# A change to a kernel

A Trainium2 kernel in raw Bass. Each change is traced through the code before it is run; then its result is given, and at the end why.

## The inputs

From the reference program:

~~~python
kernel_name = 'mk_xattn_ffn_d1_seqx_r4_57d4df'
~~~

The reference program's inputs, by name, type and shape:

~~~text
x: float32 [16, 112, 256]
ctx_1024: float32 [16, 375, 256]
mask_BxS2_ik0: int32 [16, 375]
L0_xattn_Wq: float32 [256, 256]
L0_xattn_bq: float32 [256]
L0_xattn_Wk: float32 [256, 256]
L0_xattn_bk: float32 [256]
L0_xattn_Wv: float32 [256, 256]
L0_xattn_bv: float32 [256]
L0_xattn_Wo: float32 [256, 256]
L0_xattn_bo: float32 [256]
L0_ffn_router_w: float32 [256, 8]
L0_ffn_w1: float32 [8, 256, 512]
L0_ffn_w2: float32 [8, 512, 256]
~~~

## The kernel

This version passes the check below. Parts that the changes do not touch are left out, as marked.

~~~python
from contextlib import ExitStack
import concourse.bass as bass
from concourse import mybir
F32 = mybir.dt.float32
F32R = mybir.dt.float32r
I32 = mybir.dt.int32
ALU = mybir.AluOpType
ACT = mybir.ActivationFunctionType
AX = mybir.AxisListType
P = 128
B, S, D = 16, 112, 256
C = 375
CP = C + 1
H, DK = 16, 16
E, F = 8, 512
# ... lines 16 to 21 left out
T = B * S
NT = T // P
GB = 4
NG = B // GB
SG = GB * S
TG = 2 * P
NTG = T // TG
# ... lines 29 to 35 stand in the diff
LN_EPS = 1e-5
GATE_EPS = 1e-9
PARTS = 3
HALF = H // 2
R_MASK, R_MAX, ROWS = 96, 98, 100
RINGS = 3
VC = 32
MAGIC = 0x5f3759df
# ... lines 44 to 49 stand in the diff
        self.i, self.off = i, off
        self.par, self.turn, self.n = off % 2, i + off // 2, 2 * i + off
        self.ring, self.lap = off % RINGS, off // RINGS
    def after(self, k):
        return Batch(self.i, self.off + k)
def xattn_moe_kernel(nc, x_rows, x_tiles, ctx_t, mask, wq_t, wk_t, wv_t, wo_t, bq, bk, bv, bo,
                     router_w, w1, w2, out):
    ctx = ExitStack()
    with ctx:
        def sem(name):
            return ctx.enter_context(nc.semaphore(name))
        base = (nc.sbuf_base + 63) // 64 * 64
        cursor = {"at": base, "top": base}
        def sb(name, shape, dt=F32):
            size = 4
            for n in shape[1:]:
                size *= n
            off = cursor["at"]
            cursor["at"] += (size + 63) // 64 * 64
            cursor["top"] = max(cursor["top"], cursor["at"])
            return nc.alloc_sbuf_tensor_at(name, shape, dt, offset=off)
        ident = sb("ident", [P, P])
# ... lines 72 to 83 left out
        moments = sb("moments", [P, B, 2])
        std = sb("std", [P, B])
# ... lines 86 to 93 stand in the diff
        shared = cursor["at"]
# ... lines 95 to 112 left out
        qs = [sb(f"q_stack{p}", [P, HALF, 2 * S], F32R) for p in range(RINGS - 1)]
# ... lines 114 to 121 left out
        assert cursor["at"] <= pf_end, "the masks lie where the probabilities come"
# ... lines 123 to 130 stand in the diff
        xr = sb("x_rows_sb", [S, B, D])
# ... lines 132 to 136 left out
        qs.append(sb(f"q_stack{RINGS - 1}", [P, HALF, 2 * S], F32R))
        assert cursor["at"] <= xr_at + 4 * (B * D + KD * SG), "the last ring lies where x and the first q_hi were"
        cursor["at"] = queries_end
# ... lines 140 to 158 stand in the diff
        rph = sb("router_padded_hi", [P, KD, P], F32R)
        rpl = sb("router_padded_lo", [P, KD, P], F32R)
        logits_t = [sb(f"logits_t{p}", [E, TG]) for p in range(2)]
        zeros = sb("zeros", [P, D])
# ... lines 163 to 176 stand in the diff
        expert_of = sb("expert_of_step", [1, STEPS], I32)
        w_raw = w_raw0, (sb("w1_raw1", [P, KD, F]), sb("w2_raw1", [P, KF, D]))
        w1h, w1l, w2h, w2l = zip(expert_even, expert_buffers(1))
        assert cursor["top"] <= nc.sbuf_usable_end, (cursor, nc.sbuf_usable_end)
        ps = ctx.enter_context(nc.psum_tensor("ps", [P, 8, 512], F32))
        mask_scratch = nc.dram_tensor("mask_scratch", [B, 4, CP], F32).ap()
# ... lines 183 to 189 stand in the diff
        k_stacked = [sem(f"k_stacked{p}") for p in range(RINGS)]
        q_stacked = [sem(f"q_stacked{p}") for p in range(RINGS)]
        mx_stacked = [sem(f"mx_stacked{p}") for p in range(RINGS)]
        q_written = [sem(f"q_written{p}") for p in range(2)]
        bias_in, vo_bias_in, xr_first_in, xr_rest_in, x2_in, rw_in = (sem(n) for n in (
            "bias_in", "vo_bias_in", "xr_first_in", "xr_rest_in", "x2_in", "rw_in"))
        zeros_set, const_set, ident_set, filled = (sem(n) for n in (
            "zeros_set", "const_set", "ident_set", "filled"))
        wh_ready, wl_ready, rw_ready = (sem(n) for n in (
            "wh_ready", "wl_ready", "rw_ready"))
        ch_ready, cl_ready = (sem(n) for n in ("ch_ready", "cl_ready"))
        keep_in = [sem(f"keep_in{p}") for p in range(2)]
        mask_in, mask_pad, masked_set, mask_rows_ready, mask_written = (sem(n) for n in (
            "mask_in", "mask_pad", "masked_set", "mask_rows_ready", "mask_written"))
        kproj_done, kf_ready, kh_ready, kl_ready = (sem(n) for n in (
# ... lines 205 to 212 stand in the diff
            "ot_ready", "ott_done", "rsum_ready", "an_ready", "at_done"))
        th_ready, tl_ready = (sem(n) for n in (
            "th_ready", "tl_ready"))
        stats_ready, mom_ready, std_ready, rstd_ready, xn_ready = (sem(n) for n in (
            "stats_ready", "mom_ready", "std_ready", "rstd_ready", "xn_ready"))
        xt_done, xh_ready, xl_ready = (sem(n) for n in (
            "xt_done", "xh_ready", "xl_ready"))
        qproj_done, qf_ready, qh_ready, ql_ready = (sem(n) for n in (
            "qproj_done", "qf_ready", "qh_ready", "ql_ready"))
        xb_ready, oproj_done, resid_added, chain_step, xn2_ready = (sem(n) for n in (
            "xb_ready", "oproj_done", "resid_added", "chain_step", "xn2_ready"))
        ft_done, fh_ready, fl_ready, route_done = (sem(n) for n in (
            "ft_done", "fh_ready", "fl_ready", "route_done"))
        pads_set, padded, lt_ready, logits_done = (sem(n) for n in (
            "pads_set", "padded", "lt_ready", "logits_done"))
        logits_read, shifted_ready, gate_exp = (sem(n) for n in (
# ... lines 229 to 243 stand in the diff
        def early(b, n):
            return isinstance(b.n, int) and b.n < n
        def has(b):
            return not isinstance(b.n, int) or 0 <= b.n < B
        def is_step(t):
            return not isinstance(t.n, int) or 0 <= t.n < STEPS
        @block.sync
        def _(sp):
# ... lines 252 to 263 left out
            def stack_queries(b):
                if not early(b, RINGS):
                    sp.wait_ge(st_done, QUADS * (b.n - RINGS + 1))
                if b.n >= RINGS - 1:
                    sp.wait_ge(filled, N_FILLS)
                for a in range(2):
                    row = PARTS * DK * a
                    sp.dma_start(qs[b.ring][row:row + PARTS * DK, :, S * a:S * (a + 1)].bitcast(F32),
                                 q_scratch[a, :, :, S * b.n:S * (b.n + 1)]
                                 .rearrange("c (d q) n -> (c d) q n", q=HALF)).then_inc(q_stacked[b.ring], 16)
                sp.dma_start(ks[b.ring][R_MASK:ROWS, :, :].bitcast(F32),
                             mask_scratch[b.n:b.n + 1, :, :].rearrange("a p n -> p a n")
                             .to_broadcast([4, HALF, CP])).then_inc(q_stacked[b.ring], 16)
            def stack_keys(b):
                for c, src in enumerate((kh, kh, kl)):
                    if c != 1:
                        sp.wait_ge((kh_ready, kl_ready)[c // 2], b.n + 1)
                    for a in range(2):
                        row = DK * (PARTS * a + c)
# ... lines 283 to 292 stand in the diff
                    stack_keys(b.after(2))
# ... lines 294 to 299 left out
            def load_rows(group, done):
                sp.dma_start(xr[:, group, :], x_rows[group].rearrange("b s d -> s b d")).then_inc(done, 16)
            def load_weight(n, w):
                sp.dma_start(wraw[n], w.rearrange("k p n -> p k n")).then_inc(aw_in[n], 16)
            def write_queries(g):
                sp.wait_ge(qh_ready, g + 1)
                sp.wait_ge(ql_ready, g + 1)
                for c, src in enumerate((qh, ql, qh)):
                    for t in range(KD):
                        sp.dma_start(q_scratch[t, c, :, SG * g:SG * g + SG],
                                     src[g % 2][:, t, :].bitcast(F32)).then_inc(q_written[g % 2], 16)
            second = first.after(1)
# ... lines 312 to 330 left out
            sp.dma_start(bo_b[:, :], bo.to_broadcast([P, D])).then_inc(vo_bias_in, 16)
# ... lines 332 to 348 left out
            for p in range(2):
# ... lines 350 to 359 stand in the diff
            for rows_of, done in ((xn_rows, xn_written), (total, total_written)):
                sp.dma_start(rows_of[T:TP, :].rearrange("(p n) d -> p n d", n=2),
                             zeros[:, :].rearrange("p (a d) -> p a d", a=1).to_broadcast([P, 2, D])).then_inc(done, 16)
            def token_rows(rows_of, g):
                return rows_of[g * TG:(g + 1) * TG, :].rearrange("(n p) d -> p n d", p=P)
            for g in range(NTG):
                sp.wait_ge(resid_added, g + 1)
                sp.dma_start(token_rows(total, g), x2[:, 2 * g:2 * g + 2, :]).then_inc(total_written, 16)
            for g in range(NTG):
                sp.wait_ge(xn2_ready, g + 1)
                sp.dma_start(token_rows(xn_rows, g), xn2[:, 2 * g:2 * g + 2, :]).then_inc(xn_written, 16)
            sp.wait_ge(table_ready, 1)
            def load_w(t, part, w, low_ready, arrived):
# ... lines 373 to 375 left out
                sp.dma_start(w_raw[t.par][part][:, :, :], w[bass.ds(e, 1), :, :, :].rearrange("a k p n -> p (a k) n"))\
                    .then_inc(arrived[t.par], 16)
            def load_w1(t):
# ... lines 379 to 388 stand in the diff
                if is_step(t.after(1)):
                    load_w2(t.after(1))
            zeroth = Batch(0, 0)
# ... lines 392 to 400 stand in the diff
            sp.dma_start(out, total[0:T, :].rearrange("(n p) d -> n p d", p=P)).then_inc(out_written, 16)
            sp.wait_ge(out_written, 16)
        @block.gpsimd
        def _(pool):
# ... lines 405 to 409 left out
            pool.memset(ident[:, :], 0.0).then_inc(ident_set, 1)
            pool.wait_ge(ident_set, 1)
            pool.affine_select(out=ident[:, :], in_=ident[:, :], compare_op=ALU.not_equal, fill=1.0, base=0,
                               pattern=[[-1, P]], channel_multiplier=1).then_inc(ident_set, 1)
            pool.wait_ge(ident_set, 2)
            def ctx_low(b):
                pool.wait_ge(ch_ready, b.n + 1)
                pool.tensor_tensor(cl[b.par][:, :, :], c_raw[b.par][:, :, :], ch[b.par][:, :, :].bitcast(F32),
                                   ALU.subtract).then_inc(cl_ready, 1)
            def key_low(b):
                pool.wait_ge(kh_ready, b.n + 1)
                if not early(b, 1):
                    before = b.after(-1)
# ... lines 423 to 451 left out
            second = first.after(1)
# ... lines 453 to 465 left out
            query_low(3)
# ... lines 467 to 477 stand in the diff
                if has(b.after(3)):
# ... lines 479 to 486 left out
            pool.memset(zeros[:, :], 0.0).then_inc(tri_set, 1)
            pool.wait_ge(tri_set, 1)
            pool.affine_select(out=earlier[:, :], in_=ones[:, :].bitcast(F32), compare_op=ALU.is_gt, fill=0.0, base=0,
                               pattern=[[1, P]], channel_multiplier=-1).then_inc(tri_set, 1)
            pool.wait_ge(x2_in, 16)
            pool.wait_ge(vo_bias_in, 16)
            for g in range(NTG):
                pair = slice(2 * g, 2 * g + 2)
# ... lines 495 to 520 stand in the diff
                    pool.wait_ge(total_written, 16 * (NTG + 1))
                else:
                    pool.wait_ge(y_added, 16 * 2 * t.n)
# ... lines 524 to 533 stand in the diff
        def _(act):
# ... lines 535 to 537 left out
            def ctx_high(b):
                act.wait_ge(ctx_in[b.par], 32 * (b.turn + 1))
# ... lines 540 to 544 left out
            def key_high(b):
                act.wait_ge(kf_ready, 2 * (b.n + 1))
                if not early(b, 1):
                    before = b.after(-1)
                    act.wait_ge(k_stacked[before.ring], 96 * (before.lap + 1))
# ... lines 550 to 595 left out
            second = first.after(1)
# ... lines 597 to 623 left out
            def turn(b):
                after, before = b.after(1), b.after(-1)
# ... lines 626 to 664 left out
            def silu(t):
# ... lines 666 to 669 left out
                src = ps[:, 2 * t.par:2 * t.par + 2, :].rearrange("p a (b n) -> p (a b) n", b=2)
# ... lines 671 to 677 left out
            def step(t):
                if is_step(t.after(1)):
                    w1_high(t.after(1))
                    rows_high(t.after(1))
                if is_step(t):
                    silu(t)
                    w2_high(t)
# ... lines 685 to 699 left out
        def _(dve):
# ... lines 701 to 704 left out
            def keys(b, t):
                if t == 0:
                    dve.wait_ge(keep_in[b.par], 16 * (b.turn + 1))
# ... lines 708 to 710 left out
                dve.scalar_tensor_tensor(out=kf[:, t, :], in0=ps[:, BK_KV + t, 0:CP], scalar=bk_c[:, t:t + 1],
                                         in1=keep[b.par][:, :], op0=ALU.add, op1=ALU.mult).then_inc(kf_ready, 1)
            def attn_low(b):
                dve.wait_ge(th_ready, KD * (b.n + 1))
                for k in range(KD):
                    col = slice(S * b.n, S * (b.n + 1))
                    dve.scalar_tensor_tensor(out=tl[:, k, col], in0=ps[:, BK_AT, S * k:S * (k + 1)],
                                             scalar=bv_c[:, k:k + 1], in1=th[:, k, col].bitcast(F32),
                                             op0=ALU.add, op1=ALU.subtract).then_inc(tl_ready, 1)
            def maxima(b, turns):
# ... lines 721 to 743 stand in the diff
                r = rsum[:, :].rearrange("p (q a) -> p q a", a=2)
# ... lines 745 to 748 left out
                dve.tensor_tensor(ah[:, :].rearrange("p (a q d) -> p q a d", a=2, q=HALF), o[:, :, :, 0:DK],
                                  rsum[:, :].rearrange("p (q a b) -> p q a b", a=2, b=1)
                                  .to_broadcast([S, HALF, 2, DK]), ALU.mult).then_inc(an_ready, 1)
# ... lines 752 to 756 left out
            def x_stats(g):
                dve.wait_ge(xr_rest_in if g else xr_first_in, 16)
                for b in range(GB * g, GB * (g + 1)):
                    dve.bn_stats(stats[0:S, b, :], xr[:, b, :]).then_inc(stats_ready, 1)
# ... lines 761 to 782 left out
            second, third = first.after(1), first.after(2)
# ... lines 784 to 805 left out
            queries(2)
# ... lines 807 to 813 stand in the diff
            attn_weight_low(3)
            dve.wait_ge(rw_ready, 1)
            dve.tensor_tensor(rwl[:, :, :], rw_raw[:, :, :], rwh[:, :, :].bitcast(F32), ALU.subtract)\
                .then_inc(rw_ready, 1)
            def turn(b):
# ... lines 819 to 825 stand in the diff
                    max_rows(after)
# ... lines 827 to 835 left out
            def step(ins):
                n_steps[0] += 1
                ins.then_inc(chain_step, 1)
                dve.wait_ge(chain_step, n_steps[0])
# ... lines 840 to 868 left out
            def normalise_rows(g):
                for n in (2 * g, 2 * g + 1):
                    last = dve.tensor_scalar(xn2[:, n, :], x2[:, n, :], mo2[:, n, 0:1], nw[1][:, n:n + 1],
                                             ALU.subtract, ALU.mult)
                last.then_inc(xn2_ready, 1)
            def flat_low(g):
# ... lines 875 to 881 stand in the diff
            def first_of(src, col, dst):
                step(dve.tensor_tensor(t0[:, :, :], src, wide2(col), ALU.is_equal))
                step(dve.tensor_tensor(t1[:, :, :], t0[:, :, :], pos[:, :, :], ALU.mult))
                step(dve.tensor_reduce(c1[:, :], t1[:, :, :], AX.X, ALU.max))
                step(dve.tensor_tensor(dst, t1[:, :, :], wide2(c1), ALU.is_equal))
            def find_first():
# ... lines 888 to 890 left out
                dve.wait_ge(logits_read, 1)
# ... lines 892 to 927 stand in the diff
                step(dve.tensor_scalar(step_expert[:, :], step_expert[:, :], float(E - 1), None, ALU.min))
# ... lines 929 to 935 stand in the diff
                step(dve.tensor_tensor(t1[:, :, :], t0[:, :, :], both[:, 0:NT, :].bitcast(F32), ALU.mult))
                step(dve.tensor_reduce(c2[:, :], t1[:, :, :], AX.X, ALU.add))
# ... lines 938 to 949 stand in the diff
                                  fh[t.par][:, :, :].bitcast(F32), ALU.subtract).then_inc(rl_ready, 1)
            def split_low(t, raw, high, low, ready, done):
                dve.wait_ge(ready, t.n + 1)
                dve.tensor_tensor(low[t.par][:, :, :], raw[:, :, :], high[t.par][:, :, :].bitcast(F32),
                                  ALU.subtract).then_inc(done, 1)
            def h_low(t):
                dve.wait_ge(hh_ready, t.n + 1)
# ... lines 957 to 968 stand in the diff
                    split_low(after, w_raw[after.par][0], w1h, w1l, w1h_ready, w1l_ready)
# ... lines 970 to 974 left out
                    split_low(t, w_raw[t.par][1], w2h, w2l, w2h_ready, w2l_ready)
# ... lines 976 to 984 stand in the diff
            dve.wait_ge(consts_set, 1)
# ... lines 986 to 998 left out
            find_first()
# ... lines 1000 to 1006 stand in the diff
        def _(pe):
# ... lines 1008 to 1040 left out
            def head_scores(b, turns):
                for s in turns:
                    if s == 0:
                        pe.wait_ge(q_stacked[b.ring], 48 * (b.lap + 1))
                        pe.wait_ge(k_stacked[b.ring], 96 * (b.lap + 1))
# ... lines 1046 to 1064 stand in the diff
                    for q in range(2):
                        last = pe.matmul(ps[0:CT, BK_ST + k3, 2 * S * q:2 * S * (q + 1)],
# ... lines 1067 to 1097 left out
            def turn(b):
                after, before = b.after(1), b.after(-1)
# ... lines 1100 to 1220 left out
            def rank():
                pe.wait_ge(tri_set, 2)
                pe.wait_ge(both_ready, 1)
# ... lines 1224 to 1226 left out
                for n in range(NT):
# ... lines 1228 to 1241 stand in the diff
                pe.wait_ge(w1l_ready, t.n + 1)
                if not early(t, 2):
# ... lines 1244 to 1250 left out
            def expert_out(t):
                pe.wait_ge(hl_ready, t.n + 1)
                pe.wait_ge(w2l_ready, t.n + 1)
                if not early(t, 2):
                    pe.wait_ge(y_copied, 2 * (t.n - 1))
# ... lines 1256 to 1261 left out
            def step(t):
                if is_step(t):
                    hidden(t)
                if is_step(t.after(1)):
                    rows_transpose(t.after(1))
                if is_step(t.after(-1)):
                    expert_out(t.after(-1))
# ... lines 1269 to 1280 left out
            route(NTG - 1)
# ... lines 1282 to 1287 stand in the diff
           L0_xattn_bv, L0_xattn_Wo, L0_xattn_bo, L0_ffn_router_w, L0_ffn_w1, L0_ffn_w2):
# ... lines 1289 to 1323 left out
~~~

## The check

Each version is built for the chip and then run in the instruction-level simulator with its race detector on. The run must end, and the outputs must be finite and agree with the reference within bounds. A version can fail by a data race, a semaphore race, a deadlock, NaN or inf, wrong values, a read of memory that it has not written, or a refusal by the build. The simulator fills memory that was never written with NaN and refuses most reads of bytes that still belong to an earlier tile. The race detector takes semaphore waits and drains, with what follows from them, as order. Queue order serves between TensorE's matmuls and transposes, except in the row-tile case below; on another engine it does not order a compute instruction's write after an earlier compute instruction's read, whatever the distance. It also counts as data races, when nothing orders them, two engines on one PSUM bank and 32-partition quadrant, reads included; two matmuls from different row tiles of one tiling mode into one bank and quadrant; and two Pool instructions in which different Q7 cores both read or both write the same 16 partitions, the cores being counted from each operand's start partition. A wait on an engine's compute instruction covers its earlier compute instructions. Most reads of SBUF or PSUM bytes last written under another tensor's name are refused, padding included.

## Change 1, to the kernel above

~~~diff
--- before.py
+++ after.py
@@ -29,7 +29,8 @@
 TOP = 2
 STEPS = T * TOP // TG + E - 1
 TP = T + TG
-FIRST_STEPS = 2
+NB = 2 * STEPS
+HALF_NT = NT // 2
 NEG = -1.0e9
 NEG_HI = -1000079360.0
 NEG_LO = NEG - NEG_HI
@@ -44,6 +45,7 @@
 BK_ST, BK_MAX, BK_KV, BK_OUT = 0, 3, 5, 7
 BK_AT = BK_MAX + 1
 BK_T, BK_LT, BK_L, BK_RANK, BK_Y = 6, 5, 4, 6, 4
+BK_TOKEN, BK_WEIGHT = 7, 5
 N_FILLS = 8
 class Batch:
     def __init__(self, i, off):
@@ -86,8 +88,10 @@
         rstd = sb("rstd", [P, B])
         pos = sb("gate_pos", [P, NT, E])
         eps_c = sb("eps_c", [P, 1])
-        no_row = sb("rows_of_no_token", [P, STEPS, 2, 2])
-        of_token = sb("token_and_weight", [P, NT, TOP, 2])
+        numbers_i = sb("numbers_i", [P, P + NB + NT + 1], I32)
+        numbers = sb("numbers", [P, P + NB + NT + 1])
+        place_no, block_no = numbers[:, 0:P], numbers[:, P:P + NB]
+        token_no, spare_no = numbers[:, P + NB:P + NB + NT], numbers[:, P + NB + NT:P + NB + NT + 1]
         w_raw0 = sb("w1_raw0", [P, KD, F]), sb("w2_raw0", [P, KF, D])
         wraw = [w_raw0[0][:, 0:2, 0:256], w_raw0[0][:, 0:2, 256:512],
                 w_raw0[1][:, 0:2, :], w_raw0[1][:, 2:4, :]]
@@ -123,8 +127,7 @@
         cursor["at"] = pf_end
         ot = sb("out_t", [P, QUADS * S])
         neg_max = sb("neg_max", [S, H])
-        mx_q = sb("max_cols", [S, 2, H], F32R)
-        mx = sb("max_rows", [2 * H, S], F32R)
+        mx = sb("max_rows", [H, 2, S], F32R)
         rsum = sb("rsum", [S, H])
         ah = sb("attn_rows", [S, D])
         xr_at = cursor["at"]
@@ -140,19 +143,39 @@
         cursor["at"] = attn_start
         x2 = sb("x2", [P, NT, D])
         assert cursor["at"] <= attn_start + 6 * KD * CP * 4, "x2 lies where the context's parts were"
+        hidden_at = cursor["at"]
         hf = [sb(f"h_f32{p}", [P, KF, TG]) for p in range(2)]
         hh = [sb(f"h_hi{p}", [P, KF, TG], F32R) for p in range(2)]
         hl = [sb(f"h_lo{p}", [P, KF, TG], F32R) for p in range(2)]
+        hidden_end, cursor["at"] = cursor["at"], hidden_at
+        is_place = sb("is_place", [P, TOP, NT, P], F32R)
+        is_its_block = sb("is_its_block", [P, TOP, NT, NB])
+        block_token = sb("block_token", [P, TOP, NT, NB], F32R)
+        assert cursor["at"] <= hidden_end, "the lists are made where the hidden rows come"
+        cursor["at"] = hidden_end
         fh = [sb(f"flat_t_hi{p}", [P, KD, TG], F32R) for p in range(2)]
         fl = [sb(f"flat_t_lo{p}", [P, KD, TG], F32R) for p in range(2)]
-        rows = [sb(f"rows{p}", [P, 2, D]) for p in range(2)]
+        rows = [sb(f"rows{p}", [P, 2, D]) for p in range(RINGS)]
         yo = [sb(f"y_out{p}", [P, 2, D]) for p in range(2)]
         xn2 = sb("xn2", [P, NT, D])
-        gates = [sb(f"gate{n}", [P, NT, E]) for n in range(9)]
+        gates = [sb(f"gate{n}", [P, NT, E]) for n in range(7)]
+        chosen = sb("chosen_experts", [P, TOP, NT, E])
+        of_chosen = sb("of_chosen", [P, TOP, NT, E])
         both = sb("both_experts", [P, NT + 1, E], F32R)
         gcol = [sb(f"gate_col{n}", [P, NT]) for n in range(4)]
-        of_row = sb("token_and_weight_of_row", [P, STEPS, 2, 2])
-        place = [sb(f"place{n}", [P, NT], I32) for n in range(TOP)]
+        place = sb("place", [P, TOP, NT])
+        place_i = sb("place_i", [P, TOP, NT], I32)
+        block_i = sb("block_of_i", [P, TOP, NT], I32)
+        block_of = sb("block_of", [P, TOP, NT])
+        in_block = sb("in_block", [P, TOP, NT])
+        weight = sb("weight", [P, TOP, NT])
+        weight_hi = sb("weight_hi", [P, TOP, NT], F32R)
+        weight_lo = sb("weight_lo", [P, TOP, NT], F32R)
+        block_weight = sb("block_weight", [P, TOP, NT, 2, NB], F32R)
+        spare = sb("spare", [P, NB])
+        token_i = sb("token_of_row", [P, NB], I32)
+        row_weight = sb("weight_of_row", [P, NB])
+        row_weight_lo = sb("weight_lo_of_row", [P, NB])
         nw = [sb(f"newton{n}", [P, NT]) for n in range(4)]
         st2 = sb("stats2", [P, NT, 6])
         mo2 = sb("moments2", [P, NT, 2])
@@ -163,14 +186,12 @@
         ones = sb("ones", [P, P], F32R)
         earlier = sb("earlier", [P, P], F32R)
         block_start = sb("block_start", [P, E, T // TG])
-        up_to = sb("up_to", [P, E, E])
+        rows_below = sb("rows_below", [P, E, E])
         step_no = sb("step_no", [1, STEPS, E])
-        counts = sb("counts", [P, E])
         is_block = sb("is_block", [P, E, T // TG])
         blocks = sb("blocks", [P, E])
         blocks_to = sb("blocks_to", [P, E, E])
         block_end = sb("block_end", [P, E])
-        blocks_before = sb("blocks_before", [P, E])
         first_row = sb("first_row", [P, E])
         passed = sb("passed", [1, STEPS, E])
         step_expert = sb("step_expert", [1, STEPS])
@@ -183,7 +204,6 @@
         keep_scratch = nc.dram_tensor("keep_scratch", [B, CP], F32).ap()
         q_scratch = nc.dram_tensor("q_scratch", [KD, PARTS, P, T], F32).ap()
         xn_rows = nc.dram_tensor("xn_rows", [TP, D], F32).ap()
-        sorted_rows = nc.dram_tensor("sorted_rows", [STEPS * TG, 2], F32).ap()
         total = nc.dram_tensor("total", [TP, D], F32).ap()
         aw_in = [sem(f"aw_in{n}") for n in range(4)]
         ctx_in = [sem(f"ctx_in{p}") for p in range(2)]
@@ -205,8 +225,8 @@
             "kproj_done", "kf_ready", "kh_ready", "kl_ready"))
         vproj_done, vx_ready = (sem(n) for n in (
             "vproj_done", "vx_ready"))
-        smax_done, max_read, max_split, maxt_done, mx_ready = (sem(n) for n in (
-            "smax_done", "max_read", "max_split", "maxt_done", "mx_ready"))
+        smax_done, max_read, maxt_done, mx_ready = (sem(n) for n in (
+            "smax_done", "max_read", "maxt_done", "mx_ready"))
         st_done, pf_ready, pv_done = (sem(n) for n in (
             "st_done", "pf_ready", "pv_done"))
         ot_ready, ott_done, rsum_ready, an_ready, at_done = (sem(n) for n in (
@@ -229,15 +249,18 @@
             "logits_read", "shifted_ready", "gate_exp"))
         h_done, hf_ready, hh_ready, hl_ready, w1h_ready, w1l_ready, w2h_ready, w2l_ready = (sem(n) for n in (
             "h_done", "hf_ready", "hh_ready", "hl_ready", "w1h_ready", "w1l_ready", "w2h_ready", "w2l_ready"))
-        consts_set, tri_set, both_ready, ranked, placed, table_ready, weights_ready = (sem(n) for n in (
-            "consts_set", "tri_set", "both_ready", "ranked", "placed", "table_ready", "weights_ready"))
-        tokens_set, rows_cleared, xn_written, total_written, scattered = (sem(n) for n in (
-            "tokens_set", "rows_cleared", "xn_written", "total_written", "scattered"))
+        consts_set, tri_set, both_ready, ranked, table_ready = (sem(n) for n in (
+            "consts_set", "tri_set", "both_ready", "ranked", "table_ready"))
+        numbers_set, xn_written, total_written = (sem(n) for n in (
+            "numbers_set", "xn_written", "total_written"))
+        token_blocks_ready, weight_blocks_ready, places_ready = (sem(n) for n in (
+            "token_blocks_ready", "weight_blocks_ready", "places_ready"))
+        tokens_listed, weights_listed, list_ready = (sem(n) for n in (
+            "tokens_listed", "weights_listed", "list_ready"))
         rt_done, rh_ready, rl_ready = (sem(n) for n in ("rt_done", "rh_ready", "rl_ready"))
         y_done, y_copied, y_added, out_written = (sem(n) for n in (
             "y_done", "y_copied", "y_added", "out_written"))
-        of_row_in = [sem(f"of_row_in{p}") for p in range(2)]
-        rows_in = [sem(f"rows_in{p}") for p in range(2)]
+        rows_in = [sem(f"rows_in{p}") for p in range(RINGS)]
         w1_in = [sem(f"w1_in{p}") for p in range(2)]
         w2_in = [sem(f"w2_in{p}") for p in range(2)]
         block = ctx.enter_context(nc.Block())
@@ -283,10 +306,11 @@
                         sp.dma_start(ks[b.ring][row:row + DK, :, :].bitcast(F32), src[:, a, :].bitcast(F32))\
                             .then_inc(k_stacked[b.ring], 16)
             def stack_max(b):
-                sp.wait_ge(mx_ready, b.n + 1)
-                sp.dma_start(qs[b.ring][R_MAX:ROWS, :, :].bitcast(F32)
-                             .rearrange("p q (a n) -> p (q a) n", a=2), mx[:, :].bitcast(F32))\
-                    .then_inc(mx_stacked[b.ring], 16)
+                for r in range(2):
+                    sp.wait_ge(mx_ready, 2 * b.n + r + 1)
+                    sp.dma_start(qs[b.ring][R_MAX + r:R_MAX + r + 1, :, :].bitcast(F32)
+                                 .rearrange("p q (a n) -> p (q a) n", a=2), mx[:, r, :].bitcast(F32))\
+                        .then_inc(mx_stacked[b.ring], 16)
             def turn(b):
                 if has(b.after(2)):
                     stack_queries(b.after(2))
@@ -350,10 +374,6 @@
                 sp.wait_ge(q_written[p], 96 * NG // 2)
             for b in range(B):
                 turn(Batch(0, b))
-                if b == 0:
-                    sp.wait_ge(tokens_set, 2)
-                    sp.dma_start(sorted_rows.rearrange("(s p n) c -> p s (n c)", p=P, n=2),
-                                 no_row[:, :, :, :].rearrange("p s n c -> p s (n c)")).then_inc(rows_cleared, 16)
             sp.wait_ge(vproj_done, 2 * B)
             sp.dma_start(x2[:, :, :], x_tiles.rearrange("n p d -> p n d")).then_inc(x2_in, 16)
             sp.wait_ge(tri_set, 1)
@@ -379,10 +399,6 @@
                 load_w(t, 0, w1, w1l_ready, w1_in)
             def load_w2(t):
                 load_w(t, 1, w2, w2l_ready, w2_in)
-            def load_rows_of(steps, done):
-                sp.dma_start(of_row[:, steps, :, :],
-                             sorted_rows[TG * steps.start:TG * steps.stop, :]
-                             .rearrange("(s p n) c -> p s n c", p=P, n=2)).then_inc(done, 16)
             def step(t):
                 if is_step(t.after(2)):
                     load_w1(t.after(2))
@@ -392,9 +408,6 @@
             load_w1(zeroth)
             load_w2(zeroth)
             load_w1(zeroth.after(1))
-            sp.wait_ge(scattered, 16 * TOP * NT)
-            load_rows_of(slice(0, FIRST_STEPS), of_row_in[0])
-            load_rows_of(slice(FIRST_STEPS, STEPS), of_row_in[1])
             for n in range(STEPS - 1):
                 step(Batch(0, n))
             sp.wait_ge(y_added, 16 * 2 * STEPS)
@@ -467,11 +480,13 @@
             for p in range(2):
                 pool.wait_ge(q_written[p], 96 * NG // 2)
             fill(range(6, N_FILLS))
-            pool.memset(no_row[:, :, :, 1], 0.0)
-            pool.iota(no_row[:, :, :, 0].bitcast(I32), pattern=[[0, STEPS], [1, 2]], base=T, channel_multiplier=2)\
-                .then_inc(tokens_set, 1)
-            pool.iota(of_token[:, :, :, 0].bitcast(I32), pattern=[[P, NT], [0, TOP]], base=0, channel_multiplier=1)\
-                .then_inc(tokens_set, 1)
+            pool.iota(numbers_i[:, 0:P], pattern=[[1, P]], base=0, channel_multiplier=0)
+            pool.iota(numbers_i[:, P:P + NB], pattern=[[1, NB]], base=0, channel_multiplier=0)
+            pool.iota(numbers_i[:, P + NB:P + NB + NT], pattern=[[P, NT]], base=1, channel_multiplier=1)
+            pool.iota(numbers_i[:, P + NB + NT:P + NB + NT + 1], pattern=[[1, 1]], base=T + 1, channel_multiplier=1)\
+                .then_inc(numbers_set, 1)
+            pool.wait_ge(numbers_set, 1)
+            pool.tensor_copy(numbers[:, :], numbers_i[:, :]).then_inc(numbers_set, 1)
             def turn(b):
                 if has(b.after(2)):
                     key_low(b.after(2))
@@ -495,26 +510,17 @@
                 pool.tensor_tensor(x2[:, pair, :], x2[:, pair, :],
                                    bo_b[:, :].rearrange("p (a n) -> p a n", a=1).to_broadcast([P, 2, D]),
                                    ALU.add).then_inc(xb_ready, 1)
-            pool.wait_ge(placed, 1)
-            pool.wait_ge(weights_ready, 1)
-            pool.wait_ge(rows_cleared, 16)
-            for n in range(NT):
-                for c in range(TOP):
-                    pool.indirect_dma_start(sorted_rows, bass.IndirectOffsetOnAxis(ap=place[c][:, n:n + 1], axis=0),
-                                            of_token[:, n, c, :], None).then_inc(scattered, 16)
             def token_of(t, a):
-                return bass.IndirectOffsetOnAxis(ap=of_row[:, t.n, a, 0:1].bitcast(I32), axis=0)
+                return bass.IndirectOffsetOnAxis(ap=token_i[:, 2 * t.n + a:2 * t.n + a + 1], axis=0)
             def gather_rows(t):
-                if t.n == 0:
+                if early(t, 1):
                     pool.wait_ge(xn_written, 16 * (NTG + 1))
-                    pool.wait_ge(of_row_in[0], 16)
-                if t.n == FIRST_STEPS:
-                    pool.wait_ge(of_row_in[1], 16)
-                if not early(t, 2):
-                    pool.wait_ge(rt_done, t.n - 1)
+                    pool.wait_ge(list_ready, 1)
+                if not early(t, RINGS):
+                    pool.wait_ge(rt_done, t.n - RINGS + 1)
                 for a in range(2):
-                    pool.indirect_dma_start(rows[t.par][:, a, :], None, xn_rows, token_of(t, a))\
-                        .then_inc(rows_in[t.par], 16)
+                    pool.indirect_dma_start(rows[t.ring][:, a, :], None, xn_rows, token_of(t, a))\
+                        .then_inc(rows_in[t.ring], 16)
             def add_rows(t):
                 pool.wait_ge(y_copied, 2 * (t.n + 1))
                 if early(t, 1):
@@ -524,10 +530,10 @@
                 for a in range(2):
                     pool.indirect_dma_start(total, token_of(t, a), yo[t.par][:, a, :], None, compute_op=ALU.add)\
                         .then_inc(y_added, 16)
-            for n in range(-2, STEPS + 1):
+            for n in range(-RINGS, STEPS + 1):
                 t = Batch(0, n)
-                if is_step(t.after(2)):
-                    gather_rows(t.after(2))
+                if is_step(t.after(RINGS)):
+                    gather_rows(t.after(RINGS))
                 if is_step(t.after(-1)):
                     add_rows(t.after(-1))
         @block.scalar
@@ -721,23 +727,18 @@
                 for s in turns:
                     dve.wait_ge(smax_done, H * b.n + s + 1)
                     if s == 0 and not early(b, 1):
-                        dve.wait_ge(max_split, 2 * b.n)
+                        dve.wait_ge(maxt_done, b.n)
                     dve.tensor_reduce(neg_max[:, s:s + 1], ps[0:S, BK_MAX + s % 2, 0:CP], AX.X, ALU.max,
                                       negate=True).then_inc(max_read, 1)
-            def split_max(b):
-                dve.wait_ge(max_read, H * (b.n + 1))
-                if not early(b, 1):
-                    dve.wait_ge(maxt_done, b.n)
-                dve.tensor_copy(mx_q[:, 0, :], neg_max[:, :]).then_inc(max_split, 1)
-                dve.wait_ge(max_split, 2 * b.n + 1)
-                dve.tensor_tensor(mx_q[:, 1, :], neg_max[:, :], mx_q[:, 0, :].bitcast(F32), ALU.subtract)\
-                    .then_inc(max_split, 1)
             def max_rows(b):
                 dve.wait_ge(maxt_done, b.n + 1)
                 if not early(b, 1):
                     before = b.after(-1)
-                    dve.wait_ge(mx_stacked[before.ring], 16 * (before.lap + 1))
-                dve.tensor_copy(mx[:, :], ps[0:2 * H, BK_MAX, 0:S]).then_inc(mx_ready, 1)
+                    dve.wait_ge(mx_stacked[before.ring], 32 * (before.lap + 1))
+                dve.tensor_copy(mx[:, 0, :], ps[0:H, BK_MAX, 0:S]).then_inc(mx_ready, 1)
+                dve.wait_ge(mx_ready, 2 * b.n + 1)
+                dve.tensor_tensor(mx[:, 1, :], ps[0:H, BK_MAX, 0:S], mx[:, 0, :].bitcast(F32), ALU.subtract)\
+                    .then_inc(mx_ready, 1)
             def normalise(b):
                 dve.wait_ge(ott_done, b.n + 1)
                 o = ps[0:S, BK_KV + 1, :].rearrange("p (q a d) -> p q a d", q=HALF, a=2)
@@ -807,7 +808,6 @@
             x_low(3)
             queries(3)
             maxima(first, range(8, H))
-            split_max(first)
             max_rows(first)
             keys(third, 0)
             keys(third, 1)
@@ -819,7 +819,6 @@
                 after, before = b.after(1), b.after(-1)
                 if has(after):
                     maxima(after, range(H))
-                    split_max(after)
                 if has(before):
                     normalise(before)
                 if has(after):
@@ -875,7 +874,8 @@
                 dve.wait_ge(fh_ready, g + 1)
                 dve.tensor_tensor(fl[g % 2][:, :, :], ps[:, BK_T + g % 2, :].rearrange("p (k n) -> p k n", k=KD),
                                   fh[g % 2][:, :, :].bitcast(F32), ALU.subtract).then_inc(fl_ready, 1)
-            logits, shifted, expd, picked, rest, t0, t1, second, cw = gates
+            logits, shifted, expd, rest, t0, t1, cw = gates
+            picked, second = chosen[:, 0, :, :], chosen[:, 1, :, :]
             c0, c1, c2, c3 = gcol
             def wide2(col):
                 return col[:, :].rearrange("p (n a) -> p n a", a=1).to_broadcast([P, NT, E])
@@ -892,36 +892,70 @@
                 step(dve.tensor_reduce(c0[:, :], logits[:, :, :], AX.X, ALU.max))
                 dve.tensor_tensor(shifted[:, :, :], logits[:, :, :], wide2(c0), ALU.subtract)\
                     .then_inc(shifted_ready, 1)
-                first_of(logits[:, :, :], c0, picked[:, :, :])
+                first_of(logits[:, :, :], c0, picked)
             def find_second():
-                step(dve.scalar_tensor_tensor(out=rest[:, :, :], in0=picked[:, :, :], scalar=-3.0e38,
+                step(dve.scalar_tensor_tensor(out=rest[:, :, :], in0=picked, scalar=-3.0e38,
                                               in1=logits[:, :, :], op0=ALU.mult, op1=ALU.add))
                 step(dve.tensor_reduce(c2[:, :], rest[:, :, :], AX.X, ALU.max))
-                first_of(rest[:, :, :], c2, second[:, :, :])
+                first_of(rest[:, :, :], c2, second)
                 dve.wait_ge(tri_set, 1)
-                dve.tensor_tensor(both[:, 0:NT, :], picked[:, :, :], second[:, :, :], ALU.add)\
+                dve.tensor_tensor(both[:, 0:NT, :], picked, second, ALU.add)\
                     .then_inc(both_ready, 1)
                 dve.wait_ge(both_ready, 1)
+            def each_choice(src):
+                return src[:, :, :].rearrange("p (a n) e -> p a n e", a=1).to_broadcast([P, TOP, NT, E])
             def place_rows():
                 dve.wait_ge(ranked, 1)
-                step(dve.tensor_copy(counts[:, :], ps[:, BK_RANK, NT * E:(NT + 1) * E]))
-                step(dve.tensor_tensor(is_block[:, :, :], counts[:, :].rearrange("p (e a) -> p e a", a=1)
+                step(dve.tensor_tensor(is_block[:, :, :], ps[:, BK_RANK, NT * E:(NT + 1) * E]
+                                       .rearrange("p (e a) -> p e a", a=1)
                                        .to_broadcast([P, E, T // TG]), block_start[:, :, :], ALU.is_gt))
                 step(dve.tensor_reduce(blocks[:, :], is_block[:, :, :], AX.X, ALU.add))
                 step(dve.tensor_tensor(blocks_to[:, :, :], blocks[:, :].rearrange("p (a e) -> p a e", a=1)
-                                       .to_broadcast([P, E, E]), up_to[:, :, :], ALU.mult))
-                step(dve.tensor_reduce(block_end[:, :], blocks_to[:, :, :], AX.X, ALU.add))
-                step(dve.tensor_tensor(blocks_before[:, :], block_end[:, :], blocks[:, :], ALU.subtract))
-                step(dve.tensor_scalar(first_row[:, :], blocks_before[:, :], float(TG), None, ALU.mult))
+                                       .to_broadcast([P, E, E]), rows_below[:, :, :], ALU.mult))
+                step(dve.tensor_reduce(first_row[:, :], blocks_to[:, :, :], AX.X, ALU.add))
                 step(dve.tensor_tensor(t0[:, :, :], ps[:, BK_RANK, 0:NT * E].rearrange("p (n e) -> p n e", n=NT),
                                        first_row[:, :].rearrange("p (a e) -> p a e", a=1).to_broadcast([P, NT, E]),
                                        ALU.add))
-                for one_of, c, dst in ((picked, c0, place[0]), (second, c1, place[1])):
-                    step(dve.tensor_tensor(t1[:, :, :], t0[:, :, :], one_of[:, :, :], ALU.mult))
-                    step(dve.tensor_reduce(c[:, :], t1[:, :, :], AX.X, ALU.add))
-                    last = dve.tensor_copy(dst[:, :], c[:, :])
-                last.then_inc(placed, 1)
+                step(dve.tensor_tensor(of_chosen[:, :, :, :], each_choice(t0), chosen[:, :, :, :], ALU.mult))
+                step(dve.tensor_reduce(place[:, :, :], of_chosen[:, :, :, :], AX.X, ALU.add))
+                step(dve.tensor_copy(place_i[:, :, :], place[:, :, :]))
+                step(dve.tensor_scalar(block_i[:, :, :], place_i[:, :, :], 7, None, ALU.logical_shift_right))
+                step(dve.tensor_copy(block_of[:, :, :], block_i[:, :, :]))
+                step(dve.scalar_tensor_tensor(out=in_block[:, :, :], in0=block_of[:, :, :], scalar=-float(P),
+                                              in1=place[:, :, :], op0=ALU.mult, op1=ALU.add))
+            def by_block(src):
+                return src[:, :, :].rearrange("p c (n a) -> p c n a", a=1).to_broadcast([P, TOP, NT, NB])
+            def token_blocks():
+                dve.wait_ge(numbers_set, 2)
+                step(dve.tensor_tensor(is_its_block[:, :, :, :], by_block(block_of),
+                                       block_no.rearrange("p (c n a) -> p c n a", c=1, n=1)
+                                       .to_broadcast([P, TOP, NT, NB]), ALU.is_equal))
+                dve.tensor_tensor(block_token[:, :, :, :], is_its_block[:, :, :, :],
+                                  token_no.rearrange("p (c n a) -> p c n a", c=1, a=1)
+                                  .to_broadcast([P, TOP, NT, NB]), ALU.mult).then_inc(token_blocks_ready, 1)
+            def places_in_block(c, half):
+                tiles = slice(HALF_NT * half, HALF_NT * (half + 1))
+                dve.tensor_tensor(is_place[:, c, tiles, :],
+                                  in_block[:, c, tiles].rearrange("p (n a) -> p n a", a=1).to_broadcast([P, HALF_NT, P]),
+                                  place_no.rearrange("p (n a) -> p n a", n=1).to_broadcast([P, HALF_NT, P]),
+                                  ALU.is_equal).then_inc(places_ready, 1)
+            def weight_blocks(part):
+                dve.tensor_tensor(block_weight[:, :, :, part, :], is_its_block[:, :, :, :],
+                                  by_block((weight_hi, weight_lo)[part]).bitcast(F32), ALU.mult)\
+                    .then_inc(weight_blocks_ready, 1)
+            def list_tokens():
+                dve.wait_ge(tokens_listed, 1)
+                listed = ps[:, BK_TOKEN, 0:NB]
+                step(dve.tensor_scalar(spare[:, :], listed, 0.0, spare_no, ALU.is_equal, ALU.mult))
+                dve.scalar_tensor_tensor(out=token_i[:, :], in0=listed, scalar=-1.0, in1=spare[:, :],
+                                         op0=ALU.add, op1=ALU.add).then_inc(list_ready, 1)
+            def list_weights():
+                dve.wait_ge(weights_listed, 1)
+                step(dve.tensor_copy(row_weight_lo[:, :], ps[:, BK_WEIGHT, NB:2 * NB]))
+                step(dve.tensor_tensor(row_weight[:, :], ps[:, BK_WEIGHT, 0:NB], row_weight_lo[:, :], ALU.add))
             def plan_steps():
+                step(dve.scalar_tensor_tensor(out=block_end[:, :], in0=first_row[:, :], scalar=1.0 / TG, in1=blocks[:, :],
+                                              op0=ALU.mult, op1=ALU.add))
                 step(dve.tensor_tensor(passed[:, :, :], block_end[0:1, :].rearrange("p (a e) -> p a e", a=1)
                                        .to_broadcast([1, STEPS, E]), step_no[:, :, :], ALU.is_le))
                 step(dve.tensor_reduce(step_expert[:, :], passed[:, :, :], AX.X, ALU.add))
@@ -929,7 +963,6 @@
                 dve.tensor_copy(expert_of[:, :], step_expert[:, :]).then_inc(table_ready, 1)
             def weigh():
                 dve.wait_ge(gate_exp, 1)
-                dve.wait_ge(tokens_set, 2)
                 step(dve.tensor_reduce(c0[:, :], expd[:, :, :], AX.X, ALU.add))
                 step(dve.reciprocal(c1[:, :], c0[:, :]))
                 step(dve.tensor_tensor(t0[:, :, :], expd[:, :, :], wide2(c1), ALU.mult))
@@ -938,12 +971,10 @@
                 step(dve.tensor_scalar(c3[:, :], c2[:, :], GATE_EPS, None, ALU.max))
                 step(dve.reciprocal(c0[:, :], c3[:, :]))
                 step(dve.tensor_tensor(cw[:, :, :], t1[:, :, :], wide2(c0), ALU.mult))
-                for c, one_of in enumerate((picked, second)):
-                    step(dve.tensor_tensor(t0[:, :, :], cw[:, :, :], one_of[:, :, :], ALU.mult))
-                    last = dve.tensor_reduce(of_token[:, :, c, 1], t0[:, :, :], AX.X, ALU.add)
-                    if c + 1 < TOP:
-                        step(last)
-                last.then_inc(weights_ready, 1)
+                step(dve.tensor_tensor(of_chosen[:, :, :, :], each_choice(cw), chosen[:, :, :, :], ALU.mult))
+                step(dve.tensor_reduce(weight[:, :, :], of_chosen[:, :, :, :], AX.X, ALU.add))
+                step(dve.tensor_copy(weight_hi[:, :, :], weight[:, :, :]))
+                step(dve.tensor_tensor(weight_lo[:, :, :], weight[:, :, :], weight_hi[:, :, :].bitcast(F32), ALU.subtract))
             def rows_low(t):
                 dve.wait_ge(rh_ready, t.n + 1)
                 dve.tensor_tensor(fl[t.par][:, :, :], ps[:, BK_T + t.par, :].rearrange("p (k n) -> p k n", k=KD),
@@ -957,12 +988,14 @@
                 dve.tensor_tensor(hl[t.par][:, :, :], hf[t.par][:, :, :], hh[t.par][:, :, :].bitcast(F32),
                                   ALU.subtract).then_inc(hl_ready, 1)
             def weigh_y(t):
+                if early(t, 1):
+                    list_weights()
                 dve.wait_ge(y_done, t.n + 1)
                 if not early(t, 2):
                     dve.wait_ge(y_added, 16 * 2 * (t.n - 1))
                 for a in range(2):
                     dve.tensor_scalar(yo[t.par][:, a, :], ps[:, BK_Y + t.par, D * a:D * (a + 1)],
-                                      of_row[:, t.n, a, 1:2], None, ALU.mult).then_inc(y_copied, 1)
+                                      row_weight[:, 2 * t.n + a:2 * t.n + a + 1], None, ALU.mult).then_inc(y_copied, 1)
             def expert_step(t):
                 after = t.after(1)
                 if is_step(after):
@@ -976,9 +1009,9 @@
             for b in range(T // TG):
                 dve.memset(block_start[:, :, b:b + 1], float(TG * b))
             for e in range(E):
-                dve.memset(up_to[:, e, 0:e + 1], 1.0)
-                if e + 1 < E:
-                    dve.memset(up_to[:, e, e + 1:E], 0.0)
+                if e:
+                    dve.memset(rows_below[:, e, 0:e], float(TG))
+                dve.memset(rows_below[:, e, e:E], 0.0)
             for n in range(STEPS):
                 last = dve.memset(step_no[:, n, :], float(n))
             last.then_inc(consts_set, 1)
@@ -1000,7 +1033,15 @@
             find_second()
             weigh()
             place_rows()
+            token_blocks()
+            places_in_block(0, 0)
+            places_in_block(0, 1)
             plan_steps()
+            places_in_block(1, 0)
+            places_in_block(1, 1)
+            weight_blocks(0)
+            list_tokens()
+            weight_blocks(1)
             for n in range(-1, STEPS + 1):
                 expert_step(Batch(0, n))
         @block.tensor
@@ -1046,19 +1087,18 @@
                     if s >= 2:
                         pe.wait_ge(max_read, H * b.n + s - 1)
                     elif s == 0 and not early(b, 1):
-                        pe.wait_ge(mx_ready, b.n)
+                        pe.wait_ge(mx_ready, 2 * b.n)
                     elif s == 1 and not early(b, 3):
                         pe.wait_ge(tl_ready, KD * (b.n - 2))
                     a, q = s % 2, s // 2
                     pe.matmul(ps[0:S, BK_MAX + a, 0:CP], qs[b.ring][0:R_MAX, q, S * a:S * (a + 1)],
                               ks[b.ring][0:R_MAX, q, :], start=True, stop=True).then_inc(smax_done, 1)
             def max_transpose(b):
-                pe.wait_ge(max_split, 2 * (b.n + 1))
-                pe.transpose(ps[0:2 * H, BK_MAX, 0:S], mx_q[:, :, :].rearrange("p r h -> p (r h)").bitcast(F32),
-                             ident[0:S, 0:S]).then_inc(maxt_done, 1)
+                pe.wait_ge(max_read, H * (b.n + 1))
+                pe.transpose(ps[0:H, BK_MAX, 0:S], neg_max[:, :], ident[0:S, 0:S]).then_inc(maxt_done, 1)
             def quad_scores(b, j):
                 if j == 0:
-                    pe.wait_ge(mx_stacked[b.ring], 16 * (b.lap + 1))
+                    pe.wait_ge(mx_stacked[b.ring], 32 * (b.lap + 1))
                 if not (early(b, 1) and j < 1):
                     pe.wait_ge(pf_ready, QUADS * b.n + j)
                 for k3 in range(KT):
@@ -1228,14 +1268,29 @@
                     last = pe.matmul(ps[:, BK_RANK, (n + 1) * E:wide].rearrange("p (n e) -> p n e", e=E), ones[:, :],
                                      both[:, n:n + 1, :].to_broadcast([P, NT - n, E]), start=False, stop=n == NT - 1)
                 last.then_inc(ranked, 1)
+            def list_rows():
+                pe.wait_ge(token_blocks_ready, 1)
+                tiles = [(c, n) for c in range(TOP) for n in range(NT)]
+                for c, n in tiles:
+                    if n % HALF_NT == 0:
+                        pe.wait_ge(places_ready, TOP * c + n // HALF_NT + 1)
+                    last = pe.matmul(ps[:, BK_TOKEN, 0:NB], is_place[:, c, n, :], block_token[:, c, n, :],
+                                     start=(c, n) == tiles[0], stop=(c, n) == tiles[-1])
+                last.then_inc(tokens_listed, 1)
+                pe.wait_ge(weight_blocks_ready, 2)
+                for c, n in tiles:
+                    last = pe.matmul(ps[:, BK_WEIGHT, 0:2 * NB], is_place[:, c, n, :],
+                                     block_weight[:, c, n, :, :].rearrange("p a b -> p (a b)"),
+                                     start=(c, n) == tiles[0], stop=(c, n) == tiles[-1])
+                last.then_inc(weights_listed, 1)
             def rows_transpose(t):
-                pe.wait_ge(rows_in[t.par], 32 * (t.turn + 1))
+                pe.wait_ge(rows_in[t.ring], 32 * (t.lap + 1))
                 if not early(t, 2):
                     pe.wait_ge(rl_ready, t.n - 1)
                 for k in range(KD):
                     for a in range(2):
                         last = pe.transpose(ps[:, BK_T + t.par, TG * k + P * a:TG * k + P * (a + 1)],
-                                            rows[t.par][:, a, k * P:(k + 1) * P], ident[:, :])
+                                            rows[t.ring][:, a, k * P:(k + 1) * P], ident[:, :])
                 last.then_inc(rt_done, 1)
             def hidden(t):
                 pe.wait_ge(rl_ready, t.n + 1)
@@ -1282,6 +1337,7 @@
             logits_back(NTG - 2)
             logits_back(NTG - 1)
             rank()
+            list_rows()
             for n in range(-1, STEPS + 1):
                 step(Batch(0, n))
 def kernel(x, ctx_1024, mask_BxS2_ik0, L0_xattn_Wq, L0_xattn_bq, L0_xattn_Wk, L0_xattn_bk, L0_xattn_Wv,
~~~

### Trace

1. The hunks in order.
- Constants: `NB = 2 * STEPS` = 42, `HALF_NT` = 7, `BK_TOKEN` = 7, `BK_WEIGHT` = 5. `FIRST_STEPS` goes.
- `numbers_i` and `numbers` [128, 185] replace `no_row` and `of_token`.
- `mx_q` goes; `mx` becomes [16, 2, 112].
- `is_place`, `is_its_block` and `block_token` overlay hf/hh/hl. `rows` has three slots. New are `chosen`, `place`, `block_weight`, `token_i` and `row_weight`.
- `rows_below` replaces `up_to`. `sorted_rows` goes, and semaphores are renamed.
- SP: `stack_max` issues two DMAs per batch; the clear and list loads go.
- Pool: iotas and a copy; the scatters go; gathers run three ahead.
- DVE: `max_rows` splits from PSUM; places, lists and weights are built by block.
- PE: `neg_max` is transposed directly; `list_rows` is added; rows use rings.

2. Can the new `mx` hand-off race or stall? For b=0, `max_transpose` waits `max_read` 16, then writes bank 3, partitions 0-15. DVE waits `maxt_done` 1 and raises `mx_ready` to 1, then to 2 after waiting for 1. SP waits for 1 and 2. For b=7 the counts are 15 and 16, and for b=15 they are 31 and 32. PE's next s=0 score waits `mx_ready, 2 * b.n`, so both reads of bank 3 are over. `neg_max` is rewritten only after `dve.wait_ge(maxt_done, b.n)`. `mx` is rewritten after `32 * (before.lap + 1)`, which is both DMAs of that ring, and `quad_scores` also waits for 32. Row `R_MAX + r` takes 16×112 elements in `(q a)` order. The split has one PSUM input and one SBUF input, both starting at partition 0. It closes.

3. Does the overlay fit, and does anything overwrite it too soon? `is_place` takes 2·14·128·4 = 14336 bytes. The other two take 4704 each, padded to 4736. The sum is 23808 against 6·4096 = 24576. The first hidden writes follow `h_done`, which PE raises after `list_rows`. That function waited for `weight_blocks_ready` 2, so DVE's last read of `is_its_block` is covered. `hl` follows through `hh_ready`. The whole-memory total cannot be formed: earlier allocations are left out, and growth is about 14 KB.

4. Who writes `numbers`? Four Pool iotas fill columns 0-127, 128-169, 170-183 and 184, and the last raises `numbers_set`. Pool waits for 1 and copies, raising it to 2; DVE waits for 2 in `token_blocks`, before every use of the numbers. All 185 columns are covered.

5. Is the placement right? `rows_below` holds 256 for smaller experts and 0 otherwise, so `first_row` is 256 times the earlier blocks. `block_end` is `first_row`/256 + `blocks`. A place is at most 5375; the shift by 7 gives blocks 0-41, and `in_block` gives 0-127. Token numbers plus one reach 1792, which needs 11 significant bits, while `NEG_HI` shows F32R keeping 12. Each occupied place receives one nonzero product, so the matmul lists it exactly. Weights travel as high and low halves. Three free dimensions also occur in `normalise`, whose operands are [S, HALF, 2, DK]. The values hold.

6. Do `list_rows` and DVE wait on each other? `places_ready` is needed at 1, 2, 3 and 4, in the order DVE makes c=0 then c=1. `list_tokens` waits for `tokens_listed`, raised before PE waits for `weight_blocks_ready` 2. DVE then runs `weight_blocks(1)`. There is no cycle.

7. Does bank 7 collide with later transposes? `rows_transpose(1)` writes bank 7 but needs `rows_in[1]`, whose gather follows `list_ready`, raised by DVE's last read of that bank. Closed.

8. Does bank 5 collide? `expert_out(1)` writes bank 5 without a `y_copied` wait, and `list_weights` reads bank 5 inside `weigh_y(0)`. The last line of `expert_step` is `split_low(t, w_raw[t.par][1], w2h, w2l, w2h_ready, w2l_ready)`. The loop's last trip, n=STEPS, implies that `weigh_y(t-1)` belongs to `expert_step(t)`; its own line is left out. Then `weigh_y(0)` precedes the second `w2l_ready`, for which `expert_out(1)` waits, and the reads are ordered.

9. Does the three-slot ring hold? Gather 0 waits for `xn_written` and `list_ready`. Gather 3 waits `rt_done` 1, gather 10 waits 8, and gather 20 waits 18, each being the slot's former user. PE waits `32 * (t.lap + 1)`: 32 for t=0-2, 64 for t=3 and 224 for t=20. Pool finishes the older adds in earlier trips, so `weigh_y` is not held for ever.

10. Are the addresses in one accumulation pair distinct? An empty place gives `listed` = 0, so `token_i` = -1 + (T + 1 + p) = T + p. This depends on p alone. The removed iota used `pattern=[[0, STEPS], [1, 2]]` with `channel_multiplier=2`, giving T + 2p + a, distinct for the two halves. Now column 2t and column 2t+1 both give 1792 + p wherever both places are empty.

11. Does that occur? An expert whose last block of 256 holds at most 128 rows leaves its second half empty and part of the first. With r rows left, partitions r-127 repeat. A wholly unused step repeats all 128. The 3584 choices fill between 14 and 21 steps, so some repeat is expected for ordinary routing.

12. Is there order between the two additions? In `add_rows`, `pool.wait_ge(y_added, 16 * 2 * t.n)` stands before the loop over `a`. The loop issues two `indirect_dma_start(total, ..., compute_op=ALU.add)` with no wait between them. For t=20 the wait is 640, then both go out. The DMA page of the Trainium skill says an accumulate reads its destination and writes it later, that DMAs on one queue are not thereby ordered, and that the completion semaphore must be waited for. So both DMAs access `total[1792 + p]` unordered. The addends there are zero: `xn_rows[T:TP]` is zero and the weight is zero. Output rows 0-1791 are untouched, so the values stay right and only the race remains.

13. Are the other accumulations safe? Within one step a single expert owns both halves, so real tokens are distinct. Between steps the `y_added` wait orders them. Gathers only read, so their repeated spare rows are harmless.

14. Remaining doubt: `by_block(...)` is bitcast after broadcasting, at equal element size, and no printed line refuses it. Whether the detector follows run-time indices is not printed. The earlier version passed with two unordered adds into `total` at distinct rows, which fits a detector that resolves rows but also one that exempts indirect DMAs.

15. Weighing: the handshakes, banks, overlay and arithmetic close. The one fault found is the shared spare row in the paired accumulating DMAs, met at the first step with the same partition empty in both halves. A DRAM data race is forecast, with real doubt over its detection.

Verdict before the run: it fails with a data race (chance of passing: 42 in 100).

### Result

The version failed with a data race.

~~~text
RaceCondition: Single-core race (core 0)
READ(total) without proper synchronization with prior op WRITE(total) that updates y_added to 80, but this READ only waited on y_added >= 64. Both are SDMA packets (numbered per (queue, engine) ring, over the whole run, in the order their producers registered them): prior is packet #18 on SWDGE queue 0 (qPoolDynamic) engine 9; current is packet #19 on SWDGE queue 0 (qPoolDynamic) engine 9: same ring (engine 9), but no packet from #18 up to (not including) #19 carries DMB, and a bit on the later packet itself orders nothing before it. Remedy: DMB on the earlier packet (or one between them) if t [cut]
Prior Instruction I-1489 :  PL DMACopy out=[dt.float32@total_set:[[256, 2048], [1, 256]]] in=[dt.float32@y_out0_132_set:[[512, 128], [1, 256]], dt.int32@token_of_row_159_set+4:[[42, 128], [1, 1]], R[Pool_last_index_1487]] queue=qPoolDynamic mode=Copy oob_is_err=True cce_op=AluOpType.add single_packet=False ant_dge_precooked=False  update:S[y_added]+=16
Current Instruction I-1492 :  PL DMACopy out=[dt.float32@total_set:[[256, 2048], [1, 256]]] in=[dt.float32@y_out0_132_set+256:[[512, 128], [1, 256]], dt.int32@token_of_row_159_set+5:[[42, 128], [1, 1]], R[Pool_last_index_1490]] queue=qPoolDynamic mode=Copy oob_is_err=True cce_op=AluOpType.add single_packet=False ant_dge_precooked=False  update:S[y_added]+=16
~~~

## Trying a fix

Steps 10 to 12 found it. The prior add raises `y_added` to 80 and reads offset +4; the current one, which waited for 64, reads +5. Those are columns 4 and 5 of t=2. The remedy text is cut. A repair must supply a different spare row per half.

~~~diff
--- before.py
+++ after.py
@@ -89,8 +89,8 @@
         pos = sb("gate_pos", [P, NT, E])
         eps_c = sb("eps_c", [P, 1])
-        numbers_i = sb("numbers_i", [P, P + NB + NT + 1], I32)
-        numbers = sb("numbers", [P, P + NB + NT + 1])
+        numbers_i = sb("numbers_i", [P, P + NB + NT + 2], I32)
+        numbers = sb("numbers", [P, P + NB + NT + 2])
         place_no, block_no = numbers[:, 0:P], numbers[:, P:P + NB]
-        token_no, spare_no = numbers[:, P + NB:P + NB + NT], numbers[:, P + NB + NT:P + NB + NT + 1]
+        token_no, spare_no = numbers[:, P + NB:P + NB + NT], numbers[:, P + NB + NT:P + NB + NT + 2]
         w_raw0 = sb("w1_raw0", [P, KD, F]), sb("w2_raw0", [P, KF, D])
         wraw = [w_raw0[0][:, 0:2, 0:256], w_raw0[0][:, 0:2, 256:512],
@@ -484,5 +484,5 @@
             pool.iota(numbers_i[:, P:P + NB], pattern=[[1, NB]], base=0, channel_multiplier=0)
             pool.iota(numbers_i[:, P + NB:P + NB + NT], pattern=[[P, NT]], base=1, channel_multiplier=1)
-            pool.iota(numbers_i[:, P + NB + NT:P + NB + NT + 1], pattern=[[1, 1]], base=T + 1, channel_multiplier=1)\
+            pool.iota(numbers_i[:, P + NB + NT:P + NB + NT + 2], pattern=[[P, 2]], base=T + 1, channel_multiplier=1)\
                 .then_inc(numbers_set, 1)
             pool.wait_ge(numbers_set, 1)
@@ -947,5 +947,8 @@
                 dve.wait_ge(tokens_listed, 1)
                 listed = ps[:, BK_TOKEN, 0:NB]
-                step(dve.tensor_scalar(spare[:, :], listed, 0.0, spare_no, ALU.is_equal, ALU.mult))
+                step(dve.scalar_tensor_tensor(out=spare[:, :].rearrange("p (s a) -> p s a", a=2),
+                                              in0=listed.rearrange("p (s a) -> p s a", a=2), scalar=0.0,
+                                              in1=spare_no.rearrange("p (s a) -> p s a", s=1)
+                                              .to_broadcast([P, STEPS, 2]), op0=ALU.is_equal, op1=ALU.mult))
                 dve.scalar_tensor_tensor(out=token_i[:, :], in0=listed, scalar=-1.0, in1=spare[:, :],
                                          op0=ALU.add, op1=ALU.add).then_inc(list_ready, 1)
~~~

Empty places now give T + p in even columns and T + 128 + p in odd ones, so the halves of a step share no row. The largest is 2047, inside `TP` = 2048 and the zeroed rows. `numbers` grows from 740 to 744 bytes, still padded to 768. The `y_added` wait orders different steps. The new risks are the broadcast operand's form and a later fault that this race hid; both look small. Chance of passing: 88 in 100.

The patched version passed the check.

The run confirms that distinct spare rows remove the reported race and that the build takes the broadcast operand; it was not run on a chip. The patch cures the fault at its source, the row numbers, and adds no wait, so the adds of a pair may still overlap. It gives up nothing of the change. A wait on `y_added` between the two adds in `add_rows` would also mend it, at the cost of that overlap, so a repair need not supply a different spare row per half, as was said before the run.

## Why change 1 failed

The deciding rule is in the message and on the DMA page of the Trainium skill: a shared ring does not order the second accumulate's read after the first's write. Before the change no wait stood between the two adds either; the removed iota protected them by giving each half its own spare rows.

By the code, a chip's output would not change: the gathered spare rows and their weights are zero, and `out` takes `total[0:T]`.

The trace in hindsight. The forecast was right. Steps 10 and 12 decided it, and both hold. The result settles the doubt of step 14: unordered indirect adds are checked, and the patched version passes with the same pair on distinct rows, so rows are resolved. The build also accepted the bitcast after broadcasting. Step 11 reasoned about likely routing, not printed data; the report came at t = 2. Its bound is one too wide: with exactly 128 rows left the first half is full, and no spare row repeats. Step 8 inferred the call of `weigh_y` inside `expert_step` from left-out lines, and step 3 could not form the whole-memory total; the patched version, with the first unchanged and no more padded space taken, passed.

To carry over. When a change computes the dummy destinations of paired accumulating DMAs, evaluate the index for both halves over all partitions: the halves' padding rows must be distinct too unless a completion wait or an explicit Pool drain separates the adds, even when they add only zero.
